# A change to a kernel

A Trainium2 kernel in raw Bass. Each change is traced through the code before it is run; then its result is given, and at the end why.

## The kernel

This version passes the check below. Parts that the changes do not touch are left out, as marked.

~~~python
import numpy as np
import concourse.bass as bass
from concourse import mybir
from contextlib import ExitStack
B, C, IMG, PATCH = 32, 3, 96, 16
D, TXT, SLOTS, FF = 192, 77, 64, 768
PT = 6
HT = PT // 2
TOK = PT * PT + TXT
RAD = 1
WIN = 2 * RAD + 1
QW = HT * PATCH
HALO = QW + 2 * RAD
NPOS = PATCH * QW
KK = PATCH * PATCH
KC = C * KK // 128
TAPS = WIN * WIN
DC = D // 2
NG = B // 2
T2 = 2 * TOK
MS = 4
MG = SLOTS // MS
FT = FF // 128
ALPHA, EPS = 0.99, 1e-5
BEST = 8
PRODS = 3
FAR = BEST - 1
CORN = 4 * C
OFF_AT = (2, 4, 6)
TAKE_AT = (4, 6, 8)
MASK_AT = (5, 3)
SAMP_CUT = (0, 4, 8, 12, KC * HT)
PIECES = len(SAMP_CUT) - 1
CONSTS = 7
STORE = 4
R1, R2 = 8, 17
HB = B // 2
def fusion_program(nc, x_halo, x_cols, x_quads, w_off, b_off, w_conv, bn_g, bn_b, txt, wq_t, wk_t, b_q, w_v, b_v,
                   slots, scale, fc1, fc1_b, fc2, fc2_b, norm_w, ident_in, decay_in, grid_in, base_in, off_d, far_d, out):
    f32, i32, u32 = mybir.dt.float32, mybir.dt.int32, mybir.dt.uint32
    ALU, ACT, AX = mybir.AluOpType, mybir.ActivationFunctionType, mybir.AxisListType
    ctx = ExitStack()
    with ctx:
        KEEP, SHARED = 2304, 49792
        arena = ctx.enter_context(nc.sbuf_tensor("arena", [128, KEEP + SHARED], f32))
        place = {"at": 0, "end": KEEP}
        def region(at, end):
            place["at"], place["end"] = at, end
        def carve(parts, *shape):
            n = int(np.prod(shape))
            at = place["at"]
            place["at"] = at + n
            assert place["at"] <= place["end"], (place, shape)
            v = arena[0:parts, at:at + n]
            names = "abcde"[:len(shape)]
            if len(shape) == 1:
                return v
            return v.rearrange("p (" + " ".join(names) + ") -> p " + " ".join(names),
                               **{names[i]: shape[i] for i in range(len(shape))})
        ident = carve(128, 128)
# ... lines 61 to 83 left out
        sum2, rsum2 = carve(TOK, B), carve(TOK, B)
# ... lines 85 to 115 left out
        h = carve(TOK, B, D)
        patch_at = place["at"]
        patch_tok = carve(DC, 2, B, PT * PT)
        F2N = FT * D
        f2_main = 11
        f2_at = [place["at"] + F2N * r for r in range(f2_main)]
        carve(128, f2_main, FT, D)
        f2_patch = 2 * B * PT * PT // F2N
        f2_at += [patch_at + F2N * r for r in range(f2_patch)]
        f1w = carve(DC + 1, R1, 2, FF)
        yT = carve(DC + 1, 2, SLOTS, B)
        combT = carve(2 * SLOTS, HB, TOK)
        temps_at = place["at"]
        ZR = 5
        xl = carve(TOK, 2, 2, D)
        xlT = carve(DC + 1, 3, 2, T2)
        uT = carve(DC + 1, 2, 2, T2)
        vt = carve(TOK, 3, 2, D)
        pt = carve(TOK, 2, 2, TOK)
        f2_at += [temps_at + F2N * r for r in range((place["at"] - temps_at) // F2N)]
        assert len(f2_at) == R2
        f2w = [arena[:, at:at + F2N].rearrange("p (j d) -> p j d", d=D) for at in f2_at]
        z = carve(TOK, ZR, 2, D)
        tk = carve(TOK, 2, 2, D)
        tkT = carve(DC, 2, 2, T2)
        e1 = carve(SLOTS, 3, 2, TOK)
        e2 = carve(TOK, 2, 2, SLOTS)
        dT = carve(TOK, 2, 2, SLOTS)
        region(f2_at[-1] + F2N, KEEP + SHARED)
        ybuf = carve(2 * SLOTS, HB, D)
        g1 = carve(128, 1, FF)
        g1T = carve(128, 1, FT, 128)
        y2 = carve(128, 2, D)
        b2 = carve(128, 2, D)
        psum = ctx.enter_context(nc.psum_tensor("psum", [128, 8 * 512], f32))
        bank = lambda n: psum[:, 512 * n:512 * n + 512]
        acc = psum[:, 0:KC * HT * 128]
# ... lines 153 to 158 left out
        v_ps = bank(4)[0:TOK, 0:2 * D].rearrange("p (b d) -> p b d", d=D)
        dT_ps = bank(7)[0:TOK, 0:2 * SLOTS].rearrange("p (b s) -> p b s", s=SLOTS)
        s_ps = bank(5)[0:TOK, 0:T2].rearrange("p (b t) -> p b t", t=TOK)
        y_ps = bank(5)[0:DC, 256:512].rearrange("p (b j s) -> p b j s", b=2, j=2)
        o_ps = bank(6)[0:TOK, 0:2 * D].rearrange("p (b d) -> p b d", d=D)
        l1_ps = bank(0)[0:SLOTS, 0:T2].rearrange("p (b t) -> p b t", t=TOK)
        cT_ps = bank(7)[0:SLOTS, 256:256 + T2].rearrange("p (b t) -> p b t", t=TOK)
        h1_ps = [psum[:, 1024 * q:1024 * q + 1024].rearrange("p (a n) -> p a n", n=512)[:, :, 0:FF // 2] for q in range(2)]
        h1T_ps = psum[:, 2048:2048 + FT * 128]
        y2_ps = bank(6)[:, 0:D]
        fin_ps = [(bank(6)[0:TOK, 0:D], bank(0)[0:TOK, 0:D]), (bank(7)[0:TOK, 0:D], bank(1)[0:TOK, 0:D])]
        def sem(name):
            return ctx.enter_context(nc.semaphore(name))
        ld_x, ld_first = [sem(f"ld_x{ck}") for ck in range(HT)], [sem(f"ld_first{k}") for k in range(KC)]
        ld_w, ld_qk, ld_cols, ld_const = sem("ld_w"), sem("ld_qk"), [sem("ld_cols2"), sem("ld_cols1")], sem("ld_const")
        ld_txt, ld_slots = sem("ld_txt"), sem("ld_slots")
        ld_f1, ld_f2 = [sem(f"ld_f1_{i}") for i in range(R1)], [sem(f"ld_f2_{i}") for i in range(R2)]
        ld_b2 = [sem(f"ld_b2_{i}") for i in range(2)]
        off_done, off_taken, off_masked, off_checked = sem("off_done"), sem("off_taken"), sem("off_masked"), sem("off_checked")
        hats, prod_v_done = sem("hats"), sem("prod_v_done")
        prod_v_used, outl_used = sem("prod_v_used"), sem("outl_used")
        samp_done, conv_done, conv_taken = sem("samp_done"), sem("conv_done"), sem("conv_taken")
        bn_var, bn_rstd, bn_affine, patches = sem("bn_var"), sem("bn_rstd"), sem("bn_affine"), sem("patches")
# ... lines 182 to 186 left out
        consts_made, gram_done, gram_taken = sem("consts_made"), sem("gram_done"), sem("gram_taken")
# ... lines 188 to 190 left out
                 "tok_done tkT_done tkT_taken logits_done max_done exp1_done exp2_done disp_done "
                 "cT_done dT_taken cT_taken y_done y_taken")
        s = {n: sem(n) for n in names.split()}
        fc1_done, gelu_done, h1T_done, h1T_taken, fc2_done, y2_done = (sem(n) for n in ("fc1_done", "gelu_done", "h1T_done", "h1T_taken", "fc2_done", "y2_done"))
        y_moved = [sem("y_moved0"), sem("y_moved1")]
        fin_done, out_done, stored = sem("fin_done"), sem("out_done"), sem("stored")
        rsum2_done, out_scaled, out_added = sem("rsum2_done"), sem("out_scaled"), sem("out_added")
        def hat_count(ck, i, j):
            return ck * 2 * WIN + (j + 2 if i == 0 else WIN + 1 + i)
        def window(ck, i, j):
            return xh[:, :, :, PATCH * ck + i:PATCH * ck + i + PATCH, j:j + PATCH]
        def bcast_c(w):
            return pixels(w.unsqueeze(1).broadcast_to([128, C, HT, KK]))
        def pixels(v):
            return v.rearrange("p c w (r q) -> p c w r q", q=PATCH)
        def half_of(n):
            return slice(SLOTS * (n // HB), SLOTS * (n // HB) + SLOTS)
        def steps(g_of_stage):
            last = max(lag for _, lag in g_of_stage)
            for t in range(NG + last):
                for stage, lag in g_of_stage:
                    if 0 <= t - lag < NG:
                        yield stage, t - lag
        block = ctx.enter_context(nc.Block())
        @block.sync
        def _(sp):
# ... lines 217 to 224 left out
            def load_rows(ck):
                rows = slice(PATCH * ck + (2 * RAD if ck else 0), PATCH * (ck + 1) + 2 * RAD)
                sp.dma_start(xh.rearrange("p c w r q -> p (c w) r q")[:, :, rows, :],
                             x_halo.rearrange("p c w r q -> p (c w) r q")[:, :, rows, :]).then_inc(ld_x[ck], 16)
            def store_offsets(ck):
                sp.wait_ge(off_taken, HT * (ck + 1))
                sp.dma_start(off_d[ck], off[:, ck].rearrange("p w q a -> p (w q a)")).then_inc(off_stored[ck], 16)
            def clear_samples(ck):
                sp.dma_start(far_d[ck].rearrange("p (c n) -> p c n", c=C), zeros.unsqueeze(1).broadcast_to([128, C, NPOS])).then_inc(far_cleared[ck], 16)
            def read_samples(ck):
                sp.wait_ge(far_out[ck], 16 * FAR)
                if ck:
                    sp.wait_ge(outl_used, ck)
                sp.dma_start(outl.rearrange("p w q c -> p (w q c)"), far_d[ck]).then_inc(outl_in[ck], 16)
# ... lines 239 to 258 left out
            read_samples(2)
            sp.wait_ge(samp_done, PIECES * HT)
            sp.dma_start(h[PT * PT:TOK, :, :], txt.rearrange("b t d -> t b d")).then_inc(ld_txt, 16)
            def load_first(n):
                r = n % R1
                if n >= R1:
                    sp.wait_ge(fc1_done, (n - R1) // MS + 1)
                sp.dma_start(f1w[0:DC, r], fc1[n]).then_inc(ld_f1[r], 16)
                sp.dma_start(f1w[DC:DC + 1, r, 0, :], fc1_b[n:n + 1]).then_inc(ld_f1[r], 16)
            def load_second(n):
                r = n % R2
                if n == f2_main:
                    sp.wait_ge(s["tokT_done"], NG)
                if n == f2_main + f2_patch:
                    sp.wait_ge(s["attn_done"], NG)
                if n >= R2:
                    sp.wait_ge(fc2_done, (n - R2) // MS + 1)
                sp.dma_start(f2w[r], fc2[n]).then_inc(ld_f2[r], 16)
            sp.wait_ge(conv_taken, 2 * HT)
            for n in range(R1):
                load_first(n)
            for n in range(R2):
                load_second(n)
            for q in range(R1 // MS, MG + 1):
                for n in range(MS * q, MS * q + MS):
                    if n < SLOTS:
                        load_first(n)
                for n in range(MS * q - MS, MS * q):
                    if n >= R2:
                        load_second(n)
            for n in range(0, B, STORE):
                sp.wait_ge(out_done, (n + STORE) // 2)
                sp.wait_ge(out_added, (n + STORE) // 2)
                sp.dma_start(out[n:n + STORE, 0:TOK - 1].rearrange("b t d -> t b d"), h[0:TOK - 1, n:n + STORE, :]).then_inc(stored, 16)
            sp.dma_start(out[:, TOK - 1:TOK].rearrange("b t d -> t b d"), h[TOK - 1:TOK]).then_inc(stored, 16)
            sp.wait_ge(stored, 16 * (B // STORE + 1))
        @block.tensor
        def _(pe):
            def offsets(ck, wt, dst):
                pe.wait_ge(ld_cols[ck % 2], 16)
                for k in range(KC):
                    last = nc.tensor.matmul(dst, xc[:, ck % 2, k, wt, :], woff[:, k, :], start=(k == 0), stop=(k == KC - 1))
                last.then_inc(off_done, 1)
# ... lines 302 to 443 left out
            def dispatch(g):
                pe.wait_ge(s["dT_taken"], g + 1)
                pe.wait_ge(s["z_done"], g + 1)
                if g:
                    pe.wait_ge(s["y_taken"], g)
                pe.wait_ge(s["probs_done"], min(g + 6, NG))
                for b in range(2):
                    for j in range(2):
                        last = nc.tensor.matmul(y_ps[:, b, j, :], z[:, g % ZR, b, DC * j:DC * j + DC], dT[:, g % 2, b, :], start=True, stop=True)
                last.then_inc(s["y_done"], 1)
            for stage, g in steps([(dispatch, 10), (logits, 8), (weights_transpose, 9), (directions_transpose, 7), (attend, 5),
                                   (scores, 4), (project, 3), (normed_transpose, 2), (back_to_tokens, 0)]):
                stage(g)
            pe.wait_ge(s["y_taken"], NG)
            pe.wait_ge(s["cT_taken"], NG)
            def up(q):
                for n in range(MS * q, MS * q + MS):
                    pe.wait_ge(ld_f1[n % R1], 32 * (n // R1 + 1))
                if q >= 2:
                    pe.wait_ge(gelu_done, q - 1)
                for part in range(2):
                    for j in range(2):
                        rows = DC + 1 - j
                        for i in range(MS):
                            last = nc.tensor.matmul(h1_ps[q % 2][32 * i:32 * i + 32, part, :], yT[0:rows, j, MS * q + i, :],
                                                    f1w[0:rows, (MS * q + i) % R1, j, FF // 2 * part:FF // 2 * part + FF // 2],
                                                    start=(j == 0), stop=(j == 1), tile_position=(0, 32 * i))
                last.then_inc(fc1_done, 1)
            def turn(q):
                pe.wait_ge(gelu_done, q + 1)
                if q:
                    pe.wait_ge(h1T_taken, q)
                for j in range(FT):
                    last = nc.tensor.transpose(h1T_ps[:, 128 * j:128 * j + 128], g1[:, 0, 128 * j:128 * j + 128], ident)
                last.then_inc(h1T_done, 1)
            def down(q):
                pe.wait_ge(h1T_taken, q + 1)
                for n in range(MS * q, MS * q + MS):
                    pe.wait_ge(ld_f2[n % R2], 16 * (n // R2 + 1))
                if q:
                    pe.wait_ge(y2_done, q)
                for j in range(FT):
                    for i in range(MS):
                        last = nc.tensor.matmul(y2_ps[32 * i:32 * i + 32, :], g1T[:, 0, j, 32 * i:32 * i + 32], f2w[(MS * q + i) % R2][:, j, :],
                                                start=(j == 0), stop=(j == FT - 1), tile_position=(0, 32 * i))
                last.then_inc(fc2_done, 1)
            for q in range(MG + 1):
                if q:
                    turn(q - 1)
                if q < MG:
                    up(q)
                if q:
                    down(q - 1)
            for _ in range(2 * FT * MS):
                nc.tensor.transpose(h1T_ps[:, 0:128], g1[:, 0, 0:128], ident)
            pe.wait_ge(y2_done, MG)
            pe.wait_ge(y_moved[0], 16 * MS * MG // 2)
            pe.wait_ge(y_moved[1], 16 * MS * MG // 2)
            for g in range(NG):
                if g >= 2:
                    pe.wait_ge(out_done, g - 1)
                    pe.wait_ge(out_scaled, g - 1)
                for b in range(2):
                    last = nc.tensor.matmul(fin_ps[g % 2][b], combT[half_of(2 * g), (2 * g + b) % HB, :], ybuf[half_of(2 * g), (2 * g + b) % HB, :], start=True, stop=True)
                last.then_inc(fin_done, 1)
        @block.vector
        def _(ve):
            n_step = [0]
            def then(ins):
                n_step[0] += 1
                ins.then_inc(v_step, 1)
                ve.wait_ge(v_step, n_step[0])
            def take_offsets(ck, wt, src):
                ve.wait_ge(off_done, HT * ck + wt + 1)
                nc.vector.tensor_tensor(off[:, ck, wt].rearrange("p q a -> p a q"), src.rearrange("p (a q) -> p a q", a=2),
                                        boff.rearrange("p (a q) -> p a q", a=2), ALU.add).then_inc(off_taken, 1)
# ... lines 520 to 565 left out
                then(nc.vector.tensor_tensor(bn_s[:, oc:oc + 1], bn_r[:, oc:oc + 1], gam[:, oc:oc + 1], ALU.mult))
                then(nc.vector.tensor_tensor(bn_t[:, oc:oc + 1], bn2[:, oc, 0:1], bn_s[:, oc:oc + 1], ALU.mult))
                nc.vector.tensor_tensor(bn_t[:, oc:oc + 1], bet[:, oc:oc + 1], bn_t[:, oc:oc + 1], ALU.subtract).then_inc(bn_affine, 1)
            def variances(g, mv):
                for b in range(2):
                    last = nc.vector.bn_stats(st6[:, b, 0, :], h[:, 2 * g + b, :])
                then(last)
                for b in range(2):
                    last = nc.vector.bn_aggr(mv[:, b, :], st6[:, b, 0, :])
                return last
# ... lines 576 to 589 left out
            def values(g):
                ve.wait_ge(s["vproj_done"], g + 1)
                if g >= 3:
                    ve.wait_ge(s["attn_done"], g - 2)
                nc.vector.tensor_tensor(vt[:, g % 3], v_ps, bv.unsqueeze(1).broadcast_to([TOK, 2, D]), ALU.add).then_inc(s["v_taken"], 1)
            def decayed(g):
                ve.wait_ge(s["score_done"], g + 1)
                if g >= 2:
                    ve.wait_ge(s["attn_done"], g - 1)
                nc.vector.tensor_tensor(pt[:, g % 2], s_ps, decay.unsqueeze(1).broadcast_to([TOK, 2, TOK]), ALU.mult).then_inc(s["probs_done"], 1)
# ... lines 600 to 635 left out
            for stage, g in steps([(unit, 7), (weighted, 6), (first_stats, 1), (maxima, 8), (residual, 5), (decayed, 4),
                                   (values, 3), (normed_dispatch, 8), (first_norm, 1)]):
                stage(g)
            ve.wait_ge(s["exp2_done"], NG)
            nc.vector.reciprocal(rsum2, sum2).then_inc(rsum2_done, 1)
            ve.wait_ge(rsum2_done, 1)
            for q in range(MG):
                ve.wait_ge(h1T_done, q + 1)
                if q:
                    ve.wait_ge(fc2_done, q)
                else:
                    ve.wait_ge(s["y_done"], NG)
                nc.vector.tensor_copy(g1T[:, 0].rearrange("p a b -> p (a b)"), h1T_ps).then_inc(h1T_taken, 1)
                ve.wait_ge(fc2_done, q + 1)
                ve.wait_ge(ld_b2[q % 2], 16 * (q // 2 + 1))
                if q >= 2:
                    ve.wait_ge(y_moved[q % 2], 16 * MS * (q // 2))
                nc.vector.tensor_tensor(y2[:, q % 2, :], y2_ps, b2[:, q % 2, :], ALU.add).then_inc(y2_done, 1)
            for g in range(NG):
                ve.wait_ge(fin_done, g + 1)
                n = 2 * g
                nc.vector.scalar_tensor_tensor(h[:, n, :], fin_ps[g % 2][0], rsum2[:, n:n + 1], h[:, n, :], ALU.mult, ALU.add).then_inc(out_done, 1)
        @block.scalar
        def _(ac):
            n_step = [0]
            def then(ins):
                n_step[0] += 1
                ins.then_inc(a_step, 1)
                ac.wait_ge(a_step, n_step[0])
            def hat(dst, src, center):
                then(nc.scalar.activation(dst, src, ACT.Abs, bias=-float(center)))
                nc.scalar.activation(dst, dst, ACT.Relu, bias=1.0, scale=-1.0).then_inc(hats, 1)
# ... lines 668 to 708 left out
            def take_patches(g):
                ac.wait_ge(s["tokT_done"], g + 1)
                nc.scalar.activation(h[0:PT * PT, 2 * g:2 * g + 2, :], tok_ps, ACT.Copy).then_inc(s["h_patches"], 1)
            def take_normed(g):
                ac.wait_ge(s["xlT_done"], g + 1)
                if g >= 3:
                    ac.wait_ge(s["score_done"], g - 2)
                nc.scalar.activation(xlT[0:DC, g % 3], tr_ps, ACT.Copy).then_inc(s["xlT_taken"], 1)
# ... lines 717 to 732 left out
            def take_directions(g):
                ac.wait_ge(s["tkT_done"], g + 1)
                if g >= 2:
                    ac.wait_ge(s["logits_done"], g - 1)
                nc.scalar.activation(tkT[:, g % 2], tr_ps, ACT.Copy).then_inc(s["tkT_taken"], 1)
# ... lines 738 to 749 left out
            def take_weights(g):
                ac.wait_ge(s["cT_done"], g + 1)
                if g >= 2:
                    ac.wait_ge(s["y_done"], g - 1)
                for b in range(2):
                    last = nc.scalar.activation(dT[:, g % 2, b, :], dT_ps[:, b, :], ACT.Copy, scale=a2[:, g, b:b + 1])
                last.then_inc(s["dT_taken"], 1)
                nc.scalar.activation(combT[half_of(2 * g), 2 * g % HB:2 * g % HB + 2, :], cT_ps, ACT.Copy).then_inc(s["cT_taken"], 1)
            def take_dispatched(g):
                ac.wait_ge(s["y_done"], g + 1)
                nc.scalar.activation(yT[0:DC, :, :, 2 * g:2 * g + 2].rearrange("p j s b -> p b j s"), y_ps, ACT.Copy).then_inc(s["y_taken"], 1)
            for stage, g in steps([(take_dispatched, 10), (take_weights, 9), (take_directions, 7), (squares, 6), (exps, 8),
                                   (take_queries, 3), (take_normed, 2), (take_patches, 0)]):
                stage(g)
            for q in range(MG + 1):
                if q < MG:
                    if q == 0:
                        ac.wait_ge(s["y_done"], NG)
                    if q < 2:
                        ac.dma_start(b2[:, q % 2, :], fc2_b[q]).then_inc(ld_b2[q % 2], 16)
                    ac.wait_ge(fc1_done, q + 1)
                    if q:
                        ac.wait_ge(h1T_done, q)
                    nc.scalar.activation(g1[:, 0].rearrange("p (a n) -> p a n", a=2), h1_ps[q % 2], ACT.Gelu).then_inc(gelu_done, 1)
                if q:
                    p = q - 1
                    ac.wait_ge(y2_done, p + 1)
                    for i in range(MS):
                        n = MS * p + i
                        ac.dma_start(ybuf[n:2 * SLOTS:SLOTS, :, :], y2[32 * i:32 * i + 32, p % 2, :]).then_inc(y_moved[p % 2], 16)
                    if p + 2 < MG:
                        ac.dma_start(b2[:, p % 2, :], fc2_b[p + 2]).then_inc(ld_b2[p % 2], 16)
            ac.wait_ge(rsum2_done, 1)
            for g in range(NG):
                ac.wait_ge(fin_done, g + 1)
                if g >= 4:
                    ac.wait_ge(out_added, g - 3)
                n = 2 * g + 1
                nc.scalar.activation(g1T[0:TOK, 0].rearrange("p a b -> p (a b)")[:, D * (g % 4):D * (g % 4) + D], fin_ps[g % 2][1], ACT.Copy,
                                     scale=rsum2[:, n:n + 1]).then_inc(out_scaled, 1)
        @block.gpsimd
        def _(gp):
            n_step = [0]
            def then(ins):
                n_step[0] += 1
                ins.then_inc(g_step, 1)
                gp.wait_ge(g_step, n_step[0])
# ... lines 797 to 877 left out
                def run(ins):
                    count[0] += 1
                    ins.then_inc(exact_step[ck], 1)
                    gp.wait_ge(exact_step[ck], count[0])
# ... lines 882 to 908 left out
            def check_all(ck):
                last_far = gp.value_load(off_all[0:1, ck:ck + 1].bitcast(i32))
                with gp.If(last_far > int(np.float32(RAD).view(np.int32))):
                    gather_all(ck)
                nc.gpsimd.nop().then_inc(off_checked, 1)
# ... lines 914 to 922 left out
            then(nc.gpsimd.tensor_tensor(slot_f, slot_f, slotsc, ALU.mult))
            nc.gpsimd.tensor_tensor(slotn, slotv, slot_f.broadcast_to([SLOTS, D]), ALU.mult).then_inc(slot_nd, 1)
            for oc in range(2):
                gp.wait_ge(bn_var, oc + 1)
                then(nc.gpsimd.tensor_scalar(bn_r[:, oc:oc + 1], bn2[:, oc, 1:2], EPS, None, ALU.add))
                nc.gpsimd.tensor_tensor(bn_r[:, oc:oc + 1], bn_r[:, oc:oc + 1], half_neg[0:DC, 0:1], ALU.pow).then_inc(bn_rstd, 1)
            gp.wait_ge(samp_done, PIECES * HT)
            nc.gpsimd.memset(xlT[DC:DC + 1, :, 1, :], 1.0)
            nc.gpsimd.memset(yT[DC:DC + 1, 0], 1.0).then_inc(consts_made, 1)
            gp.wait_ge(consts_made, 2)
            def first_rstd(g):
                gp.wait_ge(s["var1_done"], g + 1)
                if g >= 4:
                    gp.wait_ge(s["xl_done"], g - 3)
                then(nc.gpsimd.tensor_scalar(r1[:, g % 4, :], mv1[:, g % 4, :, 1], EPS, None, ALU.add))
                nc.gpsimd.tensor_tensor(r1[:, g % 4, :], r1[:, g % 4, :], half_neg[0:TOK, 0:2], ALU.pow).then_inc(s["rstd1_done"], 1)
            def second_factor(g):
                gp.wait_ge(s["var2_done"], g + 1)
                then(nc.gpsimd.tensor_scalar(a2[:, g, :], mv2[:, g, :, 1], 1.0 + EPS, EPS * EPS, ALU.mult, ALU.add))
                nc.gpsimd.tensor_tensor(a2[:, g, :], a2[:, g, :], half_neg[0:TOK, 0:2], ALU.pow).then_inc(s["a2_done"], 1)
            def unit_factor(g):
# ... lines 944 to 950 left out
                then(nc.gpsimd.tensor_tensor(tmp2[:, g % 4, :], tmp2[:, g % 4, :], half_neg[0:TOK, 0:2], ALU.pow))
                nc.gpsimd.tensor_tensor(f2[:, g % 4, :], tmp2[:, g % 4, :], a2[:, g, :], ALU.mult).then_inc(s["f2_done"], 1)
            for stage, g in steps([(unit_factor, 5), (second_factor, 4), (first_rstd, 0)]):
                stage(g)
            for g in range(NG):
                gp.wait_ge(out_scaled, g + 1)
                n = 2 * g + 1
                nc.gpsimd.tensor_tensor(h[:, n, :], g1T[0:TOK, 0].rearrange("p a b -> p (a b)")[:, D * (g % 4):D * (g % 4) + D], h[:, n, :], ALU.add).then_inc(out_added, 1)
_OUT = (B, TOK, D)
def kernel(x, txt, L0_tok_offset_w, L0_tok_offset_b, L0_tok_dconv_w, L0_tok_bn_gamma, L0_tok_bn_beta, L0_attn_W_qkv,
# ... lines 961 to 971 left out
    cols = x.reshape(B, C, 2, HT, halves, 8, 2, HT, PATCH).transpose(3, 5, 8, 1, 4, 7, 2, 6, 0)
# ... lines 973 to 987 left out
    beyond = np.zeros((B, C, IMG + 1, IMG + 1), x.dtype)
    beyond[:, :, :IMG, :IMG] = x
    quads = np.stack([beyond[:, :, dy:dy + IMG, dx:dx + IMG] for dy in range(2) for dx in range(2)], axis=-1).transpose(0, 2, 3, 1, 4)
    arrays = {
        "x_halo": halo.reshape(128, C, HT, HALO, wide),
        "x_cols": cols.reshape(HT, 128, KC, HT, 128),
        "x_quads": quads.reshape(B * IMG * IMG, CORN),
# ... lines 995 to 1004 left out
        "b_v": b_qkv[2 * D:],
        "slots": np.asarray(L0_ffn_slots),
        "scale": np.asarray(L0_ffn_scale).reshape(SLOTS, 1),
        "fc1": np.asarray(L0_ffn_fc1_weight).reshape(SLOTS, 2, DC, FF).transpose(0, 2, 1, 3),
        "fc1_b": np.asarray(L0_ffn_fc1_bias),
        "fc2": np.asarray(L0_ffn_fc2_weight).reshape(SLOTS, FT, 128, D).transpose(0, 2, 1, 3),
        "fc2_b": np.repeat(np.asarray(L0_ffn_fc2_bias), B, axis=0).reshape(MG, MS * B, D),
        "norm_w": np.asarray(L0_ffn_norm_weight),
        "ident_in": np.eye(128, dtype=np.float32),
        "decay_in": decay.astype(np.float32),
# ... lines 1015 to 1019 left out
    args = [nc.dram_tensor(n, a.shape, mybir.dt.from_np(a.dtype), kind="ExternalInput").ap() for n, a in arrays.items()]
    off_d = [nc.dram_tensor(f"off_d{ck}", (128, 2 * NPOS), mybir.dt.float32, kind="Internal").ap() for ck in range(HT)]
    far_d = [nc.dram_tensor(f"far_d{ck}", (128, C * NPOS), mybir.dt.float32, kind="Internal").ap() for ck in range(HT)]
    out = nc.dram_tensor("out", _OUT, mybir.dt.float32, kind="ExternalOutput").ap()
# ... lines 1024 to 1026 left out
~~~

## The check

Each version is built for the chip and then run in the instruction-level simulator with its race detector on. The run must end, and the outputs must be finite and agree with the reference within bounds. A version can fail by a data race, a semaphore race, a deadlock, NaN or inf, wrong values, a read of memory that it has not written, or a refusal by the build. The simulator fills memory that was never written with NaN and refuses most reads of bytes that still belong to an earlier tile.

## Change 1, to the kernel above

~~~diff
--- before.py
+++ after.py
@@ -33,10 +33,13 @@
 PIECES = len(SAMP_CUT) - 1
 CONSTS = 7
 STORE = 4
-R1, R2 = 8, 17
 HB = B // 2
+WIDE, NARROW = 128, D - 128
+CW = 3 * FF
+CHUNKS = 4 * MG
+RING, RING_MAIN = 13, 10
 def fusion_program(nc, x_halo, x_cols, x_quads, w_off, b_off, w_conv, bn_g, bn_b, txt, wq_t, wk_t, b_q, w_v, b_v,
-                   slots, scale, fc1, fc1_b, fc2, fc2_b, norm_w, ident_in, decay_in, grid_in, base_in, off_d, far_d, out):
+                   slots, scale, weights, fc1_b, fc2_b, norm_w, ident_in, decay_in, grid_in, base_in, off_d, far_d, out):
     f32, i32, u32 = mybir.dt.float32, mybir.dt.int32, mybir.dt.uint32
     ALU, ACT, AX = mybir.AluOpType, mybir.ActivationFunctionType, mybir.AxisListType
     ctx = ExitStack()
@@ -116,37 +119,38 @@
         h = carve(TOK, B, D)
         patch_at = place["at"]
         patch_tok = carve(DC, 2, B, PT * PT)
-        F2N = FT * D
-        f2_main = 11
-        f2_at = [place["at"] + F2N * r for r in range(f2_main)]
-        carve(128, f2_main, FT, D)
-        f2_patch = 2 * B * PT * PT // F2N
-        f2_at += [patch_at + F2N * r for r in range(f2_patch)]
-        f1w = carve(DC + 1, R1, 2, FF)
-        yT = carve(DC + 1, 2, SLOTS, B)
-        combT = carve(2 * SLOTS, HB, TOK)
+        ring_at = [place["at"] + CW * r for r in range(RING_MAIN)] + [patch_at]
+        carve(128, RING_MAIN, CW)
         temps_at = place["at"]
-        ZR = 5
         xl = carve(TOK, 2, 2, D)
         xlT = carve(DC + 1, 3, 2, T2)
         uT = carve(DC + 1, 2, 2, T2)
         vt = carve(TOK, 3, 2, D)
         pt = carve(TOK, 2, 2, TOK)
-        f2_at += [temps_at + F2N * r for r in range((place["at"] - temps_at) // F2N)]
-        assert len(f2_at) == R2
-        f2w = [arena[:, at:at + F2N].rearrange("p (j d) -> p j d", d=D) for at in f2_at]
+        ring_at += [temps_at + CW * r for r in range((place["at"] - temps_at) // CW)]
+        assert len(ring_at) == RING
+        ring = [arena[:, at:at + CW] for at in ring_at]
+        up_w = [r.rearrange("p (t n) -> p t n", n=FF) for r in ring]
+        down_w = [r.rearrange("p (i j d) -> p i j d", i=2, d=D) for r in ring]
+        y_wide = carve(WIDE, SLOTS, B)
+        y_narrow = carve(2 * NARROW, SLOTS, B)
+        combT = carve(2 * SLOTS, HB, TOK)
+        bias1 = carve(128, FF // 2)
+        bias2 = carve(128, D)
+        ffn_at = place["at"]
+        ZR = 5
         z = carve(TOK, ZR, 2, D)
         tk = carve(TOK, 2, 2, D)
         tkT = carve(DC, 2, 2, T2)
         e1 = carve(SLOTS, 3, 2, TOK)
         e2 = carve(TOK, 2, 2, SLOTS)
         dT = carve(TOK, 2, 2, SLOTS)
-        region(f2_at[-1] + F2N, KEEP + SHARED)
-        ybuf = carve(2 * SLOTS, HB, D)
+        region(ffn_at, KEEP + SHARED)
+        yT = carve(DC, 2, SLOTS, B)
         g1 = carve(128, 1, FF)
         g1T = carve(128, 1, FT, 128)
         y2 = carve(128, 2, D)
-        b2 = carve(128, 2, D)
+        pair_y = carve(2 * SLOTS, 4, D)
         psum = ctx.enter_context(nc.psum_tensor("psum", [128, 8 * 512], f32))
         bank = lambda n: psum[:, 512 * n:512 * n + 512]
         acc = psum[:, 0:KC * HT * 128]
@@ -159,21 +163,22 @@
         v_ps = bank(4)[0:TOK, 0:2 * D].rearrange("p (b d) -> p b d", d=D)
         dT_ps = bank(7)[0:TOK, 0:2 * SLOTS].rearrange("p (b s) -> p b s", s=SLOTS)
         s_ps = bank(5)[0:TOK, 0:T2].rearrange("p (b t) -> p b t", t=TOK)
-        y_ps = bank(5)[0:DC, 256:512].rearrange("p (b j s) -> p b j s", b=2, j=2)
+        y_ps = bank(5)[:, 256:512].rearrange("p (b j s) -> p b j s", b=2, j=2)
         o_ps = bank(6)[0:TOK, 0:2 * D].rearrange("p (b d) -> p b d", d=D)
         l1_ps = bank(0)[0:SLOTS, 0:T2].rearrange("p (b t) -> p b t", t=TOK)
         cT_ps = bank(7)[0:SLOTS, 256:256 + T2].rearrange("p (b t) -> p b t", t=TOK)
         h1_ps = [psum[:, 1024 * q:1024 * q + 1024].rearrange("p (a n) -> p a n", n=512)[:, :, 0:FF // 2] for q in range(2)]
         h1T_ps = psum[:, 2048:2048 + FT * 128]
         y2_ps = bank(6)[:, 0:D]
+        yT_ps = bank(7)[0:DC, 0:256].rearrange("p (j n) -> p j n", j=2)
+        pair_ps = [bank(n)[:, 0:D] for n in (2, 3)]
         fin_ps = [(bank(6)[0:TOK, 0:D], bank(0)[0:TOK, 0:D]), (bank(7)[0:TOK, 0:D], bank(1)[0:TOK, 0:D])]
         def sem(name):
             return ctx.enter_context(nc.semaphore(name))
         ld_x, ld_first = [sem(f"ld_x{ck}") for ck in range(HT)], [sem(f"ld_first{k}") for k in range(KC)]
         ld_w, ld_qk, ld_cols, ld_const = sem("ld_w"), sem("ld_qk"), [sem("ld_cols2"), sem("ld_cols1")], sem("ld_const")
         ld_txt, ld_slots = sem("ld_txt"), sem("ld_slots")
-        ld_f1, ld_f2 = [sem(f"ld_f1_{i}") for i in range(R1)], [sem(f"ld_f2_{i}") for i in range(R2)]
-        ld_b2 = [sem(f"ld_b2_{i}") for i in range(2)]
+        ld_ring, ld_bias = [sem(f"ld_ring{r}") for r in range(RING)], sem("ld_bias")
         off_done, off_taken, off_masked, off_checked = sem("off_done"), sem("off_taken"), sem("off_masked"), sem("off_checked")
         hats, prod_v_done = sem("hats"), sem("prod_v_done")
         prod_v_used, outl_used = sem("prod_v_used"), sem("outl_used")
@@ -192,7 +197,7 @@
                  "cT_done dT_taken cT_taken y_done y_taken")
         s = {n: sem(n) for n in names.split()}
         fc1_done, gelu_done, h1T_done, h1T_taken, fc2_done, y2_done = (sem(n) for n in ("fc1_done", "gelu_done", "h1T_done", "h1T_taken", "fc2_done", "y2_done"))
-        y_moved = [sem("y_moved0"), sem("y_moved1")]
+        yT_done, yT_taken, pair_done, pair_taken = sem("yT_done"), sem("yT_taken"), sem("pair_done"), sem("pair_taken")
         fin_done, out_done, stored = sem("fin_done"), sem("out_done"), sem("stored")
         rsum2_done, out_scaled, out_added = sem("rsum2_done"), sem("out_scaled"), sem("out_added")
         def hat_count(ck, i, j):
@@ -203,6 +208,14 @@
             return pixels(w.unsqueeze(1).broadcast_to([128, C, HT, KK]))
         def pixels(v):
             return v.rearrange("p c w (r q) -> p c w r q", q=PATCH)
+        def order_of_chunks():
+            for q in range(MG + 1):
+                if q < MG:
+                    yield from (("up", 2 * q), ("up", 2 * q + 1))
+                if q:
+                    yield from (("down", 2 * q - 2), ("down", 2 * q - 1))
+        chunk_of = {user: n for n, user in enumerate(order_of_chunks())}
+        user_of = {n: user for user, n in chunk_of.items()}
         def half_of(n):
             return slice(SLOTS * (n // HB), SLOTS * (n // HB) + SLOTS)
         def steps(g_of_stage):
@@ -259,37 +272,27 @@
             read_samples(2)
             sp.wait_ge(samp_done, PIECES * HT)
             sp.dma_start(h[PT * PT:TOK, :, :], txt.rearrange("b t d -> t b d")).then_inc(ld_txt, 16)
-            def load_first(n):
-                r = n % R1
-                if n >= R1:
-                    sp.wait_ge(fc1_done, (n - R1) // MS + 1)
-                sp.dma_start(f1w[0:DC, r], fc1[n]).then_inc(ld_f1[r], 16)
-                sp.dma_start(f1w[DC:DC + 1, r, 0, :], fc1_b[n:n + 1]).then_inc(ld_f1[r], 16)
-            def load_second(n):
-                r = n % R2
-                if n == f2_main:
+            def load_chunk(n):
+                r = n % RING
+                if n == RING_MAIN:
                     sp.wait_ge(s["tokT_done"], NG)
-                if n == f2_main + f2_patch:
+                if n == RING_MAIN + 1:
                     sp.wait_ge(s["attn_done"], NG)
-                if n >= R2:
-                    sp.wait_ge(fc2_done, (n - R2) // MS + 1)
-                sp.dma_start(f2w[r], fc2[n]).then_inc(ld_f2[r], 16)
+                if n >= RING:
+                    kind, pair = user_of[n - RING]
+                    sp.wait_ge(fc1_done if kind == "up" else fc2_done, pair // 2 + 1)
+                sp.dma_start(ring[r], weights[n]).then_inc(ld_ring[r], 16)
             sp.wait_ge(conv_taken, 2 * HT)
-            for n in range(R1):
-                load_first(n)
-            for n in range(R2):
-                load_second(n)
-            for q in range(R1 // MS, MG + 1):
-                for n in range(MS * q, MS * q + MS):
-                    if n < SLOTS:
-                        load_first(n)
-                for n in range(MS * q - MS, MS * q):
-                    if n >= R2:
-                        load_second(n)
-            for n in range(0, B, STORE):
-                sp.wait_ge(out_done, (n + STORE) // 2)
-                sp.wait_ge(out_added, (n + STORE) // 2)
+            sp.wait_ge(patches, 1)
+            sp.dma_start(bias1, fc1_b).then_inc(ld_bias, 16)
+            sp.dma_start(bias2, fc2_b).then_inc(ld_bias, 16)
+            for n in range(CHUNKS):
+                load_chunk(n)
+            for n in range(0, HB, STORE):
+                sp.wait_ge(out_done, n + STORE)
                 sp.dma_start(out[n:n + STORE, 0:TOK - 1].rearrange("b t d -> t b d"), h[0:TOK - 1, n:n + STORE, :]).then_inc(stored, 16)
+                sp.wait_ge(out_added, n + STORE)
+                sp.dma_start(out[HB + n:HB + n + STORE, 0:TOK - 1].rearrange("b t d -> t b d"), h[0:TOK - 1, HB + n:HB + n + STORE, :]).then_inc(stored, 16)
             sp.dma_start(out[:, TOK - 1:TOK].rearrange("b t d -> t b d"), h[TOK - 1:TOK]).then_inc(stored, 16)
             sp.wait_ge(stored, 16 * (B // STORE + 1))
         @block.tensor
@@ -448,26 +451,35 @@
                     pe.wait_ge(s["y_taken"], g)
                 pe.wait_ge(s["probs_done"], min(g + 6, NG))
                 for b in range(2):
-                    for j in range(2):
-                        last = nc.tensor.matmul(y_ps[:, b, j, :], z[:, g % ZR, b, DC * j:DC * j + DC], dT[:, g % 2, b, :], start=True, stop=True)
+                    nc.tensor.matmul(y_ps[:, b, 0, :], z[:, g % ZR, b, 0:WIDE], dT[:, g % 2, b, :], start=True, stop=True)
+                    last = nc.tensor.matmul(y_ps[:, b, 1, :], z[:, g % ZR, b, WIDE:D].unsqueeze(1).broadcast_to([TOK, 2, NARROW]), dT[:, g % 2, b, :], start=True, stop=True)
                 last.then_inc(s["y_done"], 1)
             for stage, g in steps([(dispatch, 10), (logits, 8), (weights_transpose, 9), (directions_transpose, 7), (attend, 5),
                                    (scores, 4), (project, 3), (normed_transpose, 2), (back_to_tokens, 0)]):
                 stage(g)
             pe.wait_ge(s["y_taken"], NG)
             pe.wait_ge(s["cT_taken"], NG)
+            def slots_of(q, at):
+                return ident[:, at + MS * q:at + MS * q + MS].unsqueeze(2).broadcast_to([128, MS, B])
+            def wait_chunk(kind, pair):
+                n = chunk_of[kind, pair]
+                pe.wait_ge(ld_ring[n % RING], 16 * (n // RING + 1))
             def up(q):
-                for n in range(MS * q, MS * q + MS):
-                    pe.wait_ge(ld_f1[n % R1], 32 * (n // R1 + 1))
+                for a in range(2):
+                    wait_chunk("up", 2 * q + a)
                 if q >= 2:
                     pe.wait_ge(gelu_done, q - 1)
                 for part in range(2):
+                    cols = slice(FF // 2 * part, FF // 2 * part + FF // 2)
+                    dst = h1_ps[q % 2][:, part, :]
+                    nc.tensor.matmul(dst, slots_of(q, SLOTS * part), bias1, start=True, stop=False, skip_group_check=True)
                     for j in range(2):
-                        rows = DC + 1 - j
                         for i in range(MS):
-                            last = nc.tensor.matmul(h1_ps[q % 2][32 * i:32 * i + 32, part, :], yT[0:rows, j, MS * q + i, :],
-                                                    f1w[0:rows, (MS * q + i) % R1, j, FF // 2 * part:FF // 2 * part + FF // 2],
-                                                    start=(j == 0), stop=(j == 1), tile_position=(0, 32 * i))
+                            n = MS * q + i
+                            w = up_w[chunk_of["up", n // 2] % RING]
+                            tile = 1 if j else 2 * (i % 2)
+                            last = nc.tensor.matmul(dst[32 * i:32 * i + 32], (y_narrow if j else y_wide)[:, n, :], w[:, tile, cols],
+                                                    start=False, stop=(j == 1), tile_position=(0, 32 * i), skip_group_check=True)
                 last.then_inc(fc1_done, 1)
             def turn(q):
                 pe.wait_ge(gelu_done, q + 1)
@@ -478,34 +490,57 @@
                 last.then_inc(h1T_done, 1)
             def down(q):
                 pe.wait_ge(h1T_taken, q + 1)
-                for n in range(MS * q, MS * q + MS):
-                    pe.wait_ge(ld_f2[n % R2], 16 * (n // R2 + 1))
                 if q:
                     pe.wait_ge(y2_done, q)
-                for j in range(FT):
-                    for i in range(MS):
-                        last = nc.tensor.matmul(y2_ps[32 * i:32 * i + 32, :], g1T[:, 0, j, 32 * i:32 * i + 32], f2w[(MS * q + i) % R2][:, j, :],
-                                                start=(j == 0), stop=(j == FT - 1), tile_position=(0, 32 * i))
+                nc.tensor.matmul(y2_ps, slots_of(q, 0), bias2, start=True, stop=False, skip_group_check=True)
+                for a in range(2):
+                    wait_chunk("down", 2 * q + a)
+                    w = down_w[chunk_of["down", 2 * q + a] % RING]
+                    for j in range(FT):
+                        for i in range(2):
+                            at = 32 * (2 * a + i)
+                            last = nc.tensor.matmul(y2_ps[at:at + 32, :], g1T[:, 0, j, at:at + 32], w[:, i, j, :],
+                                                    start=False, stop=(j == FT - 1), tile_position=(0, at), skip_group_check=True)
                 last.then_inc(fc2_done, 1)
+            def turn_back(q):
+                pe.wait_ge(y2_done, q + 1)
+                if q:
+                    pe.wait_ge(yT_taken, q)
+                for j in range(2):
+                    last = nc.tensor.transpose(yT_ps[:, j, :], y2[:, q % 2, DC * j:DC * j + DC], ident)
+                last.then_inc(yT_done, 1)
+            pe.wait_ge(ld_bias, 32)
             for q in range(MG + 1):
                 if q:
                     turn(q - 1)
                 if q < MG:
                     up(q)
+                if q >= 2:
+                    turn_back(q - 2)
                 if q:
                     down(q - 1)
-            for _ in range(2 * FT * MS):
-                nc.tensor.transpose(h1T_ps[:, 0:128], g1[:, 0, 0:128], ident)
-            pe.wait_ge(y2_done, MG)
-            pe.wait_ge(y_moved[0], 16 * MS * MG // 2)
-            pe.wait_ge(y_moved[1], 16 * MS * MG // 2)
-            for g in range(NG):
-                if g >= 2:
-                    pe.wait_ge(out_done, g - 1)
-                    pe.wait_ge(out_scaled, g - 1)
-                for b in range(2):
-                    last = nc.tensor.matmul(fin_ps[g % 2][b], combT[half_of(2 * g), (2 * g + b) % HB, :], ybuf[half_of(2 * g), (2 * g + b) % HB, :], start=True, stop=True)
+            turn_back(MG - 1)
+            pe.wait_ge(yT_taken, MG)
+            def gather_pair(p):
+                if p >= 2:
+                    pe.wait_ge(pair_taken, p - 1)
+                for j in range(2):
+                    last = nc.tensor.transpose(pair_ps[p % 2][:, DC * j:DC * j + DC], yT[:, j, :, p:B:HB].rearrange("p s b -> p b s"), ident[0:DC, 0:DC])
+                last.then_inc(pair_done, 1)
+            def combine(p):
+                pe.wait_ge(pair_taken, p + 1)
+                if p >= 2:
+                    pe.wait_ge(out_done, p - 1)
+                    pe.wait_ge(out_scaled, p - 1)
+                for b in range(2):
+                    rows = slice(SLOTS * b, SLOTS * b + SLOTS)
+                    last = nc.tensor.matmul(fin_ps[p % 2][b], combT[rows, p, :], pair_y[rows, p % 4, :], start=True, stop=True)
                 last.then_inc(fin_done, 1)
+            gather_pair(0)
+            for p in range(HB):
+                if p + 1 < HB:
+                    gather_pair(p + 1)
+                combine(p)
         @block.vector
         def _(ve):
             n_step = [0]
@@ -639,6 +674,9 @@
             ve.wait_ge(s["exp2_done"], NG)
             nc.vector.reciprocal(rsum2, sum2).then_inc(rsum2_done, 1)
             ve.wait_ge(rsum2_done, 1)
+            def add_first(p):
+                ve.wait_ge(fin_done, p + 1)
+                nc.vector.scalar_tensor_tensor(h[:, p, :], fin_ps[p % 2][0], rsum2[:, p:p + 1], h[:, p, :], ALU.mult, ALU.add).then_inc(out_done, 1)
             for q in range(MG):
                 ve.wait_ge(h1T_done, q + 1)
                 if q:
@@ -647,14 +685,17 @@
                     ve.wait_ge(s["y_done"], NG)
                 nc.vector.tensor_copy(g1T[:, 0].rearrange("p a b -> p (a b)"), h1T_ps).then_inc(h1T_taken, 1)
                 ve.wait_ge(fc2_done, q + 1)
-                ve.wait_ge(ld_b2[q % 2], 16 * (q // 2 + 1))
                 if q >= 2:
-                    ve.wait_ge(y_moved[q % 2], 16 * MS * (q // 2))
-                nc.vector.tensor_tensor(y2[:, q % 2, :], y2_ps, b2[:, q % 2, :], ALU.add).then_inc(y2_done, 1)
-            for g in range(NG):
-                ve.wait_ge(fin_done, g + 1)
-                n = 2 * g
-                nc.vector.scalar_tensor_tensor(h[:, n, :], fin_ps[g % 2][0], rsum2[:, n:n + 1], h[:, n, :], ALU.mult, ALU.add).then_inc(out_done, 1)
+                    ve.wait_ge(yT_done, q - 1)
+                nc.vector.tensor_copy(y2[:, q % 2, :], y2_ps).then_inc(y2_done, 1)
+            for p in range(HB):
+                ve.wait_ge(pair_done, p + 1)
+                if p >= 4:
+                    ve.wait_ge(fin_done, p - 3)
+                nc.vector.tensor_copy(pair_y[:, p % 4, :], pair_ps[p % 2]).then_inc(pair_taken, 1)
+                if p:
+                    add_first(p - 1)
+            add_first(HB - 1)
         @block.scalar
         def _(ac):
             n_step = [0]
@@ -757,35 +798,36 @@
                 nc.scalar.activation(combT[half_of(2 * g), 2 * g % HB:2 * g % HB + 2, :], cT_ps, ACT.Copy).then_inc(s["cT_taken"], 1)
             def take_dispatched(g):
                 ac.wait_ge(s["y_done"], g + 1)
-                nc.scalar.activation(yT[0:DC, :, :, 2 * g:2 * g + 2].rearrange("p j s b -> p b j s"), y_ps, ACT.Copy).then_inc(s["y_taken"], 1)
+                now = slice(2 * g, 2 * g + 2)
+                nc.scalar.activation(y_wide[:, :, now].rearrange("p s b -> p b s"), y_ps[:, :, 0, :], ACT.Copy)
+                for odd in range(2):
+                    rows = slice(NARROW * odd, NARROW * odd + NARROW)
+                    last = nc.scalar.activation(y_narrow[rows, odd:SLOTS:2, now].rearrange("p s b -> p b s"), y_ps[rows, :, 1, odd:SLOTS:2], ACT.Copy)
+                last.then_inc(s["y_taken"], 1)
             for stage, g in steps([(take_dispatched, 10), (take_weights, 9), (take_directions, 7), (squares, 6), (exps, 8),
                                    (take_queries, 3), (take_normed, 2), (take_patches, 0)]):
                 stage(g)
-            for q in range(MG + 1):
-                if q < MG:
-                    if q == 0:
-                        ac.wait_ge(s["y_done"], NG)
-                    if q < 2:
-                        ac.dma_start(b2[:, q % 2, :], fc2_b[q]).then_inc(ld_b2[q % 2], 16)
-                    ac.wait_ge(fc1_done, q + 1)
-                    if q:
-                        ac.wait_ge(h1T_done, q)
-                    nc.scalar.activation(g1[:, 0].rearrange("p (a n) -> p a n", a=2), h1_ps[q % 2], ACT.Gelu).then_inc(gelu_done, 1)
+            def take_back(q):
+                ac.wait_ge(yT_done, q + 1)
+                nc.scalar.activation(yT[:, :, MS * q:MS * q + MS, :].rearrange("p j s b -> p j (s b)"), yT_ps, ACT.Copy).then_inc(yT_taken, 1)
+            for q in range(MG):
+                if q == 0:
+                    ac.wait_ge(s["y_done"], NG)
+                ac.wait_ge(fc1_done, q + 1)
                 if q:
-                    p = q - 1
-                    ac.wait_ge(y2_done, p + 1)
-                    for i in range(MS):
-                        n = MS * p + i
-                        ac.dma_start(ybuf[n:2 * SLOTS:SLOTS, :, :], y2[32 * i:32 * i + 32, p % 2, :]).then_inc(y_moved[p % 2], 16)
-                    if p + 2 < MG:
-                        ac.dma_start(b2[:, p % 2, :], fc2_b[p + 2]).then_inc(ld_b2[p % 2], 16)
+                    ac.wait_ge(h1T_done, q)
+                nc.scalar.activation(g1[:, 0].rearrange("p (a n) -> p a n", a=2), h1_ps[q % 2], ACT.Gelu).then_inc(gelu_done, 1)
+                if q >= 2:
+                    take_back(q - 2)
+            take_back(MG - 2)
+            take_back(MG - 1)
             ac.wait_ge(rsum2_done, 1)
-            for g in range(NG):
-                ac.wait_ge(fin_done, g + 1)
-                if g >= 4:
-                    ac.wait_ge(out_added, g - 3)
-                n = 2 * g + 1
-                nc.scalar.activation(g1T[0:TOK, 0].rearrange("p a b -> p (a b)")[:, D * (g % 4):D * (g % 4) + D], fin_ps[g % 2][1], ACT.Copy,
+            for p in range(HB):
+                ac.wait_ge(fin_done, p + 1)
+                if p >= 4:
+                    ac.wait_ge(out_added, p - 3)
+                n = HB + p
+                nc.scalar.activation(g1T[0:TOK, 0].rearrange("p a b -> p (a b)")[:, D * (p % 4):D * (p % 4) + D], fin_ps[p % 2][1], ACT.Copy,
                                      scale=rsum2[:, n:n + 1]).then_inc(out_scaled, 1)
         @block.gpsimd
         def _(gp):
@@ -928,7 +970,9 @@
                 nc.gpsimd.tensor_tensor(bn_r[:, oc:oc + 1], bn_r[:, oc:oc + 1], half_neg[0:DC, 0:1], ALU.pow).then_inc(bn_rstd, 1)
             gp.wait_ge(samp_done, PIECES * HT)
             nc.gpsimd.memset(xlT[DC:DC + 1, :, 1, :], 1.0)
-            nc.gpsimd.memset(yT[DC:DC + 1, 0], 1.0).then_inc(consts_made, 1)
+            for odd in range(2):
+                last = nc.gpsimd.memset(y_narrow[NARROW * odd:NARROW * odd + NARROW, 1 - odd:SLOTS:2, :], 0.0)
+            last.then_inc(consts_made, 1)
             gp.wait_ge(consts_made, 2)
             def first_rstd(g):
                 gp.wait_ge(s["var1_done"], g + 1)
@@ -954,7 +998,7 @@
                 stage(g)
             for g in range(NG):
                 gp.wait_ge(out_scaled, g + 1)
-                n = 2 * g + 1
+                n = HB + g
                 nc.gpsimd.tensor_tensor(h[:, n, :], g1T[0:TOK, 0].rearrange("p a b -> p (a b)")[:, D * (g % 4):D * (g % 4) + D], h[:, n, :], ALU.add).then_inc(out_added, 1)
 _OUT = (B, TOK, D)
 def kernel(x, txt, L0_tok_offset_w, L0_tok_offset_b, L0_tok_dconv_w, L0_tok_bn_gamma, L0_tok_bn_beta, L0_attn_W_qkv,
@@ -988,6 +1032,14 @@
     beyond = np.zeros((B, C, IMG + 1, IMG + 1), x.dtype)
     beyond[:, :, :IMG, :IMG] = x
     quads = np.stack([beyond[:, :, dy:dy + IMG, dx:dx + IMG] for dy in range(2) for dx in range(2)], axis=-1).transpose(0, 2, 3, 1, 4)
+    fc1 = np.asarray(L0_ffn_fc1_weight).reshape(SLOTS // 2, 2, D, FF)
+    narrow = fc1[:, :, WIDE:].reshape(SLOTS // 2, 128, FF)
+    up = np.stack([fc1[:, 0, :WIDE], narrow, fc1[:, 1, :WIDE]], axis=2).reshape(SLOTS // 2, 128, CW)
+    down = np.asarray(L0_ffn_fc2_weight).reshape(SLOTS // 2, 2, FT, 128, D).transpose(0, 3, 1, 2, 4).reshape(SLOTS // 2, 128, CW)
+    order = [("up", n) for n in (0, 1)]
+    for q in range(1, MG + 1):
+        order += [("up", n) for n in (2 * q, 2 * q + 1) if q < MG] + [("down", n) for n in (2 * q - 2, 2 * q - 1)]
+    weights = np.stack([(up if kind == "up" else down)[n] for kind, n in order])
     arrays = {
         "x_halo": halo.reshape(128, C, HT, HALO, wide),
         "x_cols": cols.reshape(HT, 128, KC, HT, 128),
@@ -1005,10 +1057,9 @@
         "b_v": b_qkv[2 * D:],
         "slots": np.asarray(L0_ffn_slots),
         "scale": np.asarray(L0_ffn_scale).reshape(SLOTS, 1),
-        "fc1": np.asarray(L0_ffn_fc1_weight).reshape(SLOTS, 2, DC, FF).transpose(0, 2, 1, 3),
-        "fc1_b": np.asarray(L0_ffn_fc1_bias),
-        "fc2": np.asarray(L0_ffn_fc2_weight).reshape(SLOTS, FT, 128, D).transpose(0, 2, 1, 3),
-        "fc2_b": np.repeat(np.asarray(L0_ffn_fc2_bias), B, axis=0).reshape(MG, MS * B, D),
+        "weights": weights,
+        "fc1_b": np.asarray(L0_ffn_fc1_bias).reshape(SLOTS, 2, FF // 2).transpose(1, 0, 2).reshape(128, FF // 2),
+        "fc2_b": np.concatenate([np.asarray(L0_ffn_fc2_bias)] * 2),
         "norm_w": np.asarray(L0_ffn_norm_weight),
         "ident_in": np.eye(128, dtype=np.float32),
         "decay_in": decay.astype(np.float32),
~~~

### Trace

1. The diff in order.
   - Constants: R1 and R2 go; WIDE=128, NARROW=64, CW=2304, CHUNKS=64, RING=13, RING_MAIN=10 arrive. `weights` replaces fc1 and fc2.
   - SBUF: one ring of 13; `y_wide`, `y_narrow`, `bias1`, `bias2`, `pair_y`. `yT` moves to the late region; `ybuf` and `b2` go.
   - PSUM: `y_ps` widens to 128 rows; `yT_ps` is in bank 7, `pair_ps` in banks 2 and 3.
   - Semaphores: `ld_ring`, `ld_bias`, `yT_done`/`yT_taken`, `pair_done`/`pair_taken`; `y_moved` goes.
   - SP: bias loads after `patches`, `load_chunk`, new store order.
   - PE: dispatch, up, down, `turn_back`, `gather_pair`, `combine`; warm-up transposes go.
   - VectorE, ScalarE and GpSimd: new copies, output pairing (p, 16+p) and zero fill.
   - Host: packing of weights and biases.

2. Does the layout fit? Let X be the end of `patch_tok`. Temps total 768+1356+904+1152+452 = 4632 words.
   - Old end: X+12672+12288+4096+1808+4608+5376 = X+40848.
   - New `ffn_at`: X+23040+4632+2048+2048+1808+384+192 = X+34152. The late region adds 4096+768+768+384+768 = 6784, giving X+40936.
   - Growth is 88 words (352 bytes). If only `h` and `patch_tok` precede X after KEEP, X = 2304+6144+2304 = 10752 and the end is 51688 of 52096 words, or 206752 of 208384 bytes. The carves before `h` are left out, so X is not certain.
   - `ring_at` has 10+1+4632//2304 = 13 entries, so the assert holds. `patch_tok` is exactly 2304 words.

3. Are ring slots reused safely? The chunk order is up0, up1, up2, up3, down0, down1, up4, and so on; the host list is the same. Chunk 13 waits for the user of chunk 0, up pair 0: `fc1_done` ≥ 1. A down pair waits for `fc2_done` ≥ pair//2+1. PE asks for 16*(n//13+1), and each slot has its own semaphore, so partial increments of two DMAs cannot mix. Chunk 10 takes patch memory after `tokT_done` 16. Chunks 11 and 12 take temps 0 to 4608 after `attn_done` 16, the same 4608 words under the same wait as before. The last chunk, 63, waits for the user of chunk 50, which PE consumes earlier. Neither a race nor a cycle comes from the ring.

4. Is dispatch shaped correctly? `z[..., WIDE:D]` broadcast to [113,2,64] gives 128 stationary columns, so rows 0–63 and 64–127 both hold the narrow features. The wide part fills 128 rows. `y_ps` uses 256 words of bank 5. ScalarE copies [128,2,64] to `y_wide` and [64,2,32] to each half of `y_narrow`, even slots low and odd slots high. GpSimd zeros exactly the complementary slots, SBUF only. The printed first-quadrant accesses of bank 5 already shared all the waits; the added rows are quadrant 3 under the same `y_taken` and `probs_done`. `scores` is left out.

5. Does the bias seed accumulate correctly? `up` issues a 128-row matmul with start=True over one bank, then only start=False. The Trainium skill's PSUM page says such a first matmul clears the bits of the whole bank over the written quadrants and sets its own columns; later ones add. All four quadrants and all 384 columns are seeded. Column 32i+b selects row 64*part+4q+i of `bias1`, and the host transpose places that half of that slot's bias there. At q=15, part 1, the columns are 124–127, in range. The seed comes from PE, so the warning on engine-written seeds does not apply. `down` is alike: bank 6, rows 4q+i of `bias2`; the copied rows 64–127 meet zeros.

6. Are the weights paired correctly? The up chunk is [wide even, narrow pair, wide odd], read as tile 0 or 2 for j=0 and tile 1 for j=1. Narrow rows 64–127 are the odd slot, matching `y_narrow`. The down chunk is p,(i j d) on both sides, and `at` = 32*(2a+i) selects slot 4q+2a+i. Both agree.

7. Does `turn_back` deadlock or overwrite? Vector writes `y2[q%2]` for q≥2 after `yT_done` ≥ q-1, which is `turn_back(q-2)`. PE at iteration 2 runs turn(1), up(2), turn_back(0), down(1). turn_back(0) needs y2_done 1, following down(0) of iteration 1. Iteration 9: turn_back(7) needs yT_taken 7, from take_back(6), which ScalarE issues after gelu(8); PE finished up(8) in iteration 8. Last: turn_back(14) needs yT_taken 14, take_back(13), inside the ScalarE loop; turn_back(15) needs take_back(14), just after it. No cycle. `yT_ps` bank 7 follows `cT_taken` 16.

8. Does late memory overwrite live data? `yT` lies over z, tk, tkT and most of e1; `g1` over the e1 tail, e2 and dT (words 4096–4864 against an end at 4782). ScalarE writes g1 after `y_done` 16 and `fc1_done` 1, when PE is past `y_taken` 16 and `cT_taken` 16. `g1T`, `y2` and `pair_y` start beyond 4782. The attention readers partly left out feed these counts.

9. Does the pair stage match `combT`? `yT[:, j, :, p:B:HB]` gives batches p and p+16; viewed b then s, rows are 64b+s. `combT` keeps batch n in half n//16, index n%16, the same. The two row tiles write different banks (6 and 0, or 7 and 1), so the skill's row-tile collision is avoided. Banks 2 and 3 were last read by gelu(15), covered by turn(15). `pair_ps` is rewritten at p=2 after pair_taken 1; `pair_y` slot 0 at p=4 after fin_done 1. PE p=0 issues gathers 0 and 1, then combine(0); Vector copies 0 and 1 before waiting fin_done 1. Last: copy 15, add_first(14), add_first(15). No cycle.

10. Are the outputs and counts right? Vector handles batch p, ScalarE and GpSimd 16+p, with `rsum2` indexed by batch. Stores: 4 loops × 2 + 1 = 9, and the wait is 16*(8+1). `ld_bias` receives 32 and is waited at 32, its total. The removed `y_moved` and `ld_b2` waits guarded only removed DMAs.

11. Do moved addresses hit sampling or convolution data? The biases wait for `patches` and `conv_taken`. The memsets of `xlT` and `y_narrow` (X+29720 to X+31768) wait for `samp_done`, at new addresses. The carves that could lie there are left out, so this stays open without a shown fault. What increments `patches` is also left out.

12. The printed lines close every ordering, shape and index examined. The riskiest new access is `y_narrow`'s memset at its new address; a printed guard is `gp.wait_ge(samp_done, PIECES * HT)`. Next is the stride-0 stationary operand with the accumulated bias, closed by start=True over the full bank. The forecast is a pass, with remaining doubt in the unseen early carves.

Verdict before the run: it passes the check (chance of passing: 77 in 100).

### Result

The version was refused by the build.

~~~text
AssertionError: matmul: the stationary operand (lhsT) lowers to [[52096, 113], [0, 2], [1, 64]], which must be a [K, M] pattern with exactly one free dimension (got 3 dims including the partition dim); slice or rearrange lhsT so its free dims merge (the compiler back end: "RHS AP can only have one free dimension")
  line 1075, in kernel: fusion_program(nc, *args, off_d, far_d, out)
  line 298, in fusion_program: @block.tensor
  line 459, in _: stage(g)
  line 455, in dispatch: last = nc.tensor.matmul(y_ps[:, b, 1, :], z[:, g % ZR, b, WIDE:D].unsqueeze(1).broadcast_to([TOK, 2, NARROW]), dT[:, g % 2, b, :], start=True, stop=True)
~~~

## Trying a fix

The message, whole, refuses `dispatch`'s second matmul. Its stationary pattern has partition step 52096 (KEEP + SHARED) over TOK = 113, then [0, 2] and [1, 64]. The change's `unsqueeze(1).broadcast_to([TOK, 2, NARROW])` created two free dims that cannot merge. `slots_of` repeats the slip with [1, 4], [0, 32]; so does `gather_pair`, whose data is likely the stationary operand, with [16, 2], [32, 64]. A repair must keep every result in its rows with one free dim per stationary operand. Two 64-column matmuls supply both narrow copies; four 32-column seeds supply each bias. Laying `yT` out as (half, slot) by pair makes each gather one step of 16 and preserves the 64b+s rows of `combT`. This needs no new buffer.

~~~diff
--- before.py
+++ after.py
@@ -147,5 +147,5 @@
         dT = carve(TOK, 2, 2, SLOTS)
         region(ffn_at, KEEP + SHARED)
-        yT = carve(DC, 2, SLOTS, B)
+        yT = carve(DC, 2, 2 * SLOTS, HB)
         g1 = carve(128, 1, FF)
         g1T = carve(128, 1, FT, 128)
@@ -453,5 +453,8 @@
                 for b in range(2):
                     nc.tensor.matmul(y_ps[:, b, 0, :], z[:, g % ZR, b, 0:WIDE], dT[:, g % 2, b, :], start=True, stop=True)
-                    last = nc.tensor.matmul(y_ps[:, b, 1, :], z[:, g % ZR, b, WIDE:D].unsqueeze(1).broadcast_to([TOK, 2, NARROW]), dT[:, g % 2, b, :], start=True, stop=True)
+                    for odd in range(2):
+                        at = NARROW * odd
+                        last = nc.tensor.matmul(y_ps[at:at + NARROW, b, 1, :], z[:, g % ZR, b, WIDE:D], dT[:, g % 2, b, :],
+                                                start=True, stop=True, tile_position=(0, at))
                 last.then_inc(s["y_done"], 1)
             for stage, g in steps([(dispatch, 10), (logits, 8), (weights_transpose, 9), (directions_transpose, 7), (attend, 5),
@@ -460,6 +463,6 @@
             pe.wait_ge(s["y_taken"], NG)
             pe.wait_ge(s["cT_taken"], NG)
-            def slots_of(q, at):
-                return ident[:, at + MS * q:at + MS * q + MS].unsqueeze(2).broadcast_to([128, MS, B])
+            def slot_of(n):
+                return ident[:, n:n + 1].broadcast_to([128, B])
             def wait_chunk(kind, pair):
                 n = chunk_of[kind, pair]
@@ -473,5 +476,7 @@
                     cols = slice(FF // 2 * part, FF // 2 * part + FF // 2)
                     dst = h1_ps[q % 2][:, part, :]
-                    nc.tensor.matmul(dst, slots_of(q, SLOTS * part), bias1, start=True, stop=False, skip_group_check=True)
+                    for i in range(MS):
+                        nc.tensor.matmul(dst[32 * i:32 * i + 32], slot_of(SLOTS * part + MS * q + i), bias1,
+                                         start=True, stop=False, tile_position=(0, 32 * i), skip_group_check=True)
                     for j in range(2):
                         for i in range(MS):
@@ -493,5 +498,7 @@
                 if q:
                     pe.wait_ge(y2_done, q)
-                nc.tensor.matmul(y2_ps, slots_of(q, 0), bias2, start=True, stop=False, skip_group_check=True)
+                for i in range(MS):
+                    nc.tensor.matmul(y2_ps[32 * i:32 * i + 32, :], slot_of(MS * q + i), bias2,
+                                     start=True, stop=False, tile_position=(0, 32 * i), skip_group_check=True)
                 for a in range(2):
                     wait_chunk("down", 2 * q + a)
@@ -526,5 +533,5 @@
                     pe.wait_ge(pair_taken, p - 1)
                 for j in range(2):
-                    last = nc.tensor.transpose(pair_ps[p % 2][:, DC * j:DC * j + DC], yT[:, j, :, p:B:HB].rearrange("p s b -> p b s"), ident[0:DC, 0:DC])
+                    last = nc.tensor.transpose(pair_ps[p % 2][:, DC * j:DC * j + DC], yT[:, j, :, p], ident[0:DC, 0:DC])
                 last.then_inc(pair_done, 1)
             def combine(p):
@@ -810,5 +817,9 @@
             def take_back(q):
                 ac.wait_ge(yT_done, q + 1)
-                nc.scalar.activation(yT[:, :, MS * q:MS * q + MS, :].rearrange("p j s b -> p j (s b)"), yT_ps, ACT.Copy).then_inc(yT_taken, 1)
+                src = yT_ps.rearrange("p j (s b) -> p j s b", b=B)
+                for half in range(2):
+                    at = SLOTS * half + MS * q
+                    last = nc.scalar.activation(yT[:, :, at:at + MS, :], src[:, :, :, HB * half:HB * half + HB], ACT.Copy)
+                last.then_inc(yT_taken, 1)
             for q in range(MG):
                 if q == 0:
~~~

Every printed stationary operand now has one free dim, and `yT` keeps its 4096 words. Each 32-row seed starts its own quadrant, and semaphore counts stay the same because only the last instruction increments. New risks are the step of 0 in the 32-column selector, the 64-column tile at position (0, 64), and ScalarE copies with three free dims. The unseen early carves may still hide a race behind the build refusal. A pass is more likely than not. Chance of passing: 72 in 100.

The patched version failed with a data race.

~~~text
RaceCondition: Serialization hazard (Pool instruction with Q7 core 4 writing SBUF partitions 64-79 then Pool instruction with Q7 core 0 writing SBUF partitions 64-79): the earlier instruction is Pool instruction #231 and engine Pool is only synchronized with Pool instructions through #230 when the current instruction issues; two Q7 cores both reading, or both writing, the same 16 SBUF partitions at the same time can corrupt data and hang the Pool engine (seen on trn2 hardware). Make the Pool engine wait for the earlier instruction's completion before it issues the current one.
Earlier instruction:
I-6737 :  PL TensorTensor wait:S[g_step]>=152 out=[dt.float32@arena_set+1959:[[52096, 96], [1, 1]]] in=[dt.float32@arena_set+1959:[[52096, 96], [1, 1]], dt.float32@arena_set+1916:[[52096, 96], [1, 1]]] op=AluOpType.pow  update:S[bn_rstd]++1
Current instruction:
[cut]
~~~

### A second try, on top of the first

The first fault is gone: the build now accepts the kernel, and a Pool race that the refusal hid shows. The earlier instruction, #231, is the second `bn_r` pow over 96 partitions from 0, so core 4 writes 64-79. The current instruction is cut, but core 0 writing 64-79 matches the change's `y_narrow` memset for odd = 1, whose operand starts at partition 64. Pool is synchronized only through #230. The old ones memset lay at partition 96, outside the pow's range. The same memset also conflicts with the `xlT` memset: core 0 serves partition 96 there, core 2 serves 96-111 here. The repair here completes both earlier instructions first. Waiting for `bn_rstd` at 2 covers both pows; `then` completes the `xlT` fill. The odd = 0 memset touches only 0-63.

~~~diff
--- before.py
+++ after.py
@@ -981,5 +981,6 @@
                 nc.gpsimd.tensor_tensor(bn_r[:, oc:oc + 1], bn_r[:, oc:oc + 1], half_neg[0:DC, 0:1], ALU.pow).then_inc(bn_rstd, 1)
             gp.wait_ge(samp_done, PIECES * HT)
-            nc.gpsimd.memset(xlT[DC:DC + 1, :, 1, :], 1.0)
+            gp.wait_ge(bn_rstd, 2)
+            then(nc.gpsimd.memset(xlT[DC:DC + 1, :, 1, :], 1.0))
             for odd in range(2):
                 last = nc.gpsimd.memset(y_narrow[NARROW * odd:NARROW * odd + NARROW, 1 - odd:SLOTS:2, :], 0.0)
~~~

`bn_rstd` receives one increment per pow, both earlier in Pool's own stream, so waiting for 2 cannot deadlock. The `g_step` count stays in order through `then`. The two `y_narrow` memsets share no partitions, and the printed `consts_made` wait follows them. The remaining risk is a later fault: a race from the moved early addresses, the 64-column tile, the zero-step selector or the `yT` copies, none of which is yet shown to pass. Chance of passing: 76 in 100.

The patched version passed the check.

The run confirms the one-free-dim operands and the ordered Pool fills in the simulator; the patched version was not run on a chip. Both faults are cured. Pool gives up overlap: `xlT`'s fill waits for the pows and `y_narrow`'s for that fill, though only the `y_narrow` memset for odd = 1 shares partitions with an earlier instruction under another core. PE issues four seeds for one and two narrow matmuls for one, and fills 64 narrow slot columns per half, of which ScalarE reads 32. No run tested alone the `then` on `xlT`, nor the changes to `slots_of` and `gather_pair`.

## Why change 1 failed

The build decides the first fault by the message's own rule: lhsT is a [K, M] pattern, one partition dim and one free dim. Before the change plain slices kept it, such as `z[:, g % ZR, b, DC * j:DC * j + DC]`, the fc1 bias arrived as an extra row of `f1w`, and Vector added the fc2 bias from `b2`.

The second fault follows another rule. In a Pool compute instruction the Q7 cores are counted from the operand's start partition, and the GPSIMD page of the Trainium skill says that program order is no barrier between them. The old memsets both started at partition 96, so core 0 served both. The new memset for odd = 1 starts at 64, so its core 0 meets the pow's core 4 on partitions 64-79. The message cuts off the later instruction; that it is this memset is inferred from the printed code.

On a chip. The build refuses this version, so no program exists and nothing reaches a chip.

The trace in hindsight. Step 4 went wrong. It counts "128 stationary columns" and does not ask whether the repeat of step 0 and the run of step 1 collapse into one free dim. Step 5 omits the same question for `ident[...].unsqueeze(2).broadcast_to([128, MS, B])`, and step 9 for `yT[:, j, :, p:B:HB].rearrange("p s b -> p b s")`. Step 12 closes its "stride-0 stationary operand" with start=True, a flag that governs PSUM bits. The step of 0 was itself no obstacle: the patched version keeps it in `ident[:, n:n + 1].broadcast_to([128, B])` and passes.

Steps 4 and 11 also missed the Pool race. Step 4 checks which slots the memsets zero, and step 11 their addresses and the `samp_done` wait. Neither compares the new start partition 64 with the Pool instructions just before, though the `bn_r` pow and the `xlT` memset are both printed. Step 12 names this memset as the riskiest access but looks only at its address and the `samp_done` wait, and its claim that the printed lines close every ordering and shape examined is false. The space, ring and semaphore counts of steps 2, 3 and 7 recount correctly.

To carry over. When a change feeds a matmul or PE transpose a broadcast, strided or rearranged stationary operand, write out its step and count pairs and check that the free dims merge into one; a correct column total does not show this. When it moves a Pool operand's start partition, recount which Q7 core serves each 16 partitions against every earlier Pool instruction not yet waited for.
